# A change to a kernel

A Trainium2 kernel in raw Bass. Each change is traced through the code before it is run; then its result is given, and at the end why.

## The inputs

From the reference program:

~~~python
kernel_name = 'mk_adaln_d2_jaxref_r8_ace0a3'
~~~

The reference program's inputs, by name, type and shape:

~~~text
L0_attn_x: float32 [1, 1024, 512]
L0_attn_A_log: float32 [512, 16]
L0_attn_D: float32 [512]
L0_attn_x_proj_w: float32 [48, 512]
L0_attn_dt_proj_w: float32 [512, 16]
L0_attn_dt_proj_b: float32 [512]
L0_ffn_base_W: float32 [512, 512]
L0_ffn_base_b: float32 [512]
L0_ffn_router_W: float32 [15, 512]
L0_ffn_router_b: float32 [15]
L0_ffn_A: float32 [8, 16, 512]
L0_ffn_B: float32 [8, 512, 16]
L0_ffn_expert_map: int32 [15]
L0_c: float32 [1, 512]
L0_wmod: float32 [512, 3072]
L1_attn_w_attn: float32 [512, 1536]
L1_attn_b_attn: float32 [1536]
L1_attn_w_proj: float32 [512, 512]
L1_attn_b_proj: float32 [512]
L1_ffn_w_gate: float32 [1376, 512]
L1_ffn_w_up: float32 [1376, 512]
L1_ffn_w_down: float32 [512, 1376]
L1_c: float32 [1, 512]
L1_wmod: float32 [512, 3072]
~~~

## The kernel

This version passes the check below. Parts that the changes do not touch are left out, as marked.

~~~python
import math
from contextlib import ExitStack
import numpy as np
import concourse.bass as bass
from concourse import mybir
SQRT_HALF = 0.5 ** 0.5
P = 128
T, D = 1024, 512
NT, DC = T // P, D // P
HALF = 512
NS, RANK = 16, 16
E, R, NR = 8, 16, 15
NH, HD = 32, 16
GH = 4
NG = NH // GH
INTER = 1376
IC = (INTER + P - 1) // P
EPS = 1e-5
QK_ORDER = ((0, 0), (4, 0), (1, 0), (5, 0), (0, 1), (4, 1), (1, 1), (5, 1),
            (2, 0), (6, 0), (3, 0), (7, 0), (2, 1), (6, 1), (3, 1), (7, 1))
S_QK = 11
QK_FIRST = 2
LEAD = 12
MAGIC = 12582912.0
LOW = -3e38
ATT_K = 96
ATT_R = 3
ATT_A = 24
ATT_S = ATT_K + ATT_A
ATT_ALL = ATT_S + ATT_R
PARTS_Q = (0, 0, 1, 1, 0, 2)
PARTS_K = (0, 1, 0, 1, 2, 0)
# ... lines 33 to 36 left out
ALU = mybir.AluOpType
ACT = mybir.ActivationFunctionType
AX = mybir.AxisListType.X
UNITS = (
# ... lines 41 to 50 left out
NU = len(UNITS)
FU = NU * GH
U_A = 3
SUNITS = tuple(u for i in range(NT) for u in
               [(None, i, kb) for kb in range(i // 4 * 4, i + 1)] + [(j, i, 0) for j in range(GH) if i >= 4])
SU = len(SUNITS)
assert SU == FU
S_ALL = NG * SU
S_PRO = SU + LEAD
T_AT = 4
S_RING, S_POS, T_POS = [], [], []
# ... lines 62 to 68 left out
C_BANK, B_BANK, DA_BANK = 4, 5, 6
def program(nc, a, out):
    ctx = ExitStack()
    with ctx:
        KB = 1024
        base = 16512
        def at(name, kb, shape, dt=F32, off=0):
            return nc.alloc_sbuf_tensor_at(name, shape, dt, offset=base + int(kb * KB) + off)
# ... lines 77 to 82 left out
        def tiny(name, shape, dt=F32):
            n = int(np.prod(shape[1:])) * (2 if dt == BF16 else 4)
            t = nc.alloc_sbuf_tensor_at(name, shape, dt, offset=base + small[0])
            small[0] += (n + 31) // 32 * 32
            assert small[0] <= 30 * KB
            return t
# ... lines 89 to 94 left out
        sc = tiny("sc", [P, 2, DC])
        modc = tiny("modc", [P, 2, 6, DC])
        modt = tiny("modt", [P, 2, DC])
# ... lines 98 to 102 left out
        nA = tiny("nA", [P, DC * NS])
        dtb = tiny("dtb", [P, DC])
        Dp = tiny("Dp", [P, DC])
        bqk = tiny("bqk", [P, 8])
        state = tiny("state", [P, DC * NS])
        wrk = at("wrk", 30, [P, 512])
        F_AT, H_AT, WP_AT, G_AT = 32, 80, 96, 104
        wmod = at("wmod", F_AT, [P, DC, 6 * D])
        wg = at("wg", F_AT, [P, DC, INTER])
        wu = at("wu", F_AT, [P, DC, INTER], off=DC * INTER * 4)
        OT = at("OT", F_AT + 43, [P, T])
        hT = at("hT", H_AT, [P, DC, T])
        AO = at("AO", H_AT, [P, NT, D])
        wproj = at("wproj", WP_AT, [P, DC, D])
        wbase = at("wbase", G_AT, [P, DC, D])
        war = at("war", G_AT + 8, [P, DC, E * R + NR])
# ... lines 119 to 122 left out
        dtT = at("dtT", G_AT + 40, [P, DC, T])
        uT = at("uT", G_AT + 56, [P, DC, T])
        xn8 = at("xn8", G_AT + 56, [P, NT, D])
        RG = G_AT + 72
        xn0 = at("xn0", RG, [P, NT, D])
        sp_log = at("sp_log", G_AT + 16, [P, DC, HALF])
# ... lines 129 to 133 left out
        hs = at("hs", RG, [P, DC, HALF])
# ... lines 135 to 159 left out
        V = at("V", G_AT + 70, [P, NT, NH, 32])
# ... lines 161 to 170 left out
        AOT = at("AOT", G_AT + 54, [P, DC, T])
# ... lines 172 to 181 left out
        ps = ctx.enter_context(nc.psum_tensor("ps", [P, 8, HALF], F32))
        parts_dram = nc.dram_tensor("parts_dram", (3, 2 * D, T), BF16, kind="Internal").ap()
        sems = {}
        def sem(name):
            if name not in sems:
                sems[name] = ctx.enter_context(nc.semaphore(name))
            return sems[name]
# ... lines 189 to 203 left out
        S = sems
        block = ctx.enter_context(nc.Block())
        def half(h):
            return slice(h * HALF, (h + 1) * HALF)
        def tile(t):
            return slice(t * P, (t + 1) * P)
        def s_steps(t, k):
            early = 16 - S_QK
            return early + (S_PRO - early) * (t * DC + k + 1) // (NT * DC)
        def qk_bank(i):
            return i if i < 4 else 4 + i % 4
        def ln_bank(l, h):
            return 4 * (1 - h) if l == 0 else 4 * h
        def pj_bank(t):
            return (0, 1, 2, 6, 4, 5, 7, 6)[t]
        N_ALL = 2 * NS
        def dbx_count(n, c):
            return n * DC + c + 1 if n < NS else NS * DC + (n - NS) * (DC - 1) + c + 1
        def prep_act(n):
            return range(4 * (n - 1), min(4 * n, 7 * DC)) if 1 <= n < NS else range(0)
        PREP = ((0, 0), (0, 1), (1, 0), (2, 0), (3, 0), (0, 2), (1, 1), (2, 1), (3, 1), (0, 3), (1, 2), (2, 2), (3, 2),
                (1, 3), (2, 3), (3, 3))
        CLAMP = {4: 0, 5: 1, 8: 2, 11: 3}
        def prep_pool(n):
            return PREP[16 * (n - 3) // 12:16 * (n - 2) // 12] if 3 <= n < NS - 1 else ()
        SLOTS = {}
        for i_ in range(6):
            SLOTS[1 + i_] = ("cols", 0, 2 + i_ // 2, i_ % 2 * 2)
        for i_ in range(2):
            SLOTS[7 + i_] = ("row", 0, 5, i_)
        for i_, m_ in enumerate((12, 13, 14, 15, 17, 18, 19, 20)):
            SLOTS[m_] = ("cols", 1, (0, 1, 3, 4)[i_ // 2], i_ % 2 * 2)
        for i_ in range(4):
            SLOTS[21 + i_] = ("row", 1, (2, 5)[i_ // 2], i_ % 2)
            SLOTS[25 + i_] = ("y", None, None, i_)
        MODS = [m_ for m_ in sorted(SLOTS) if SLOTS[m_][0] != "y"]
        MOD_NO = {m_: i_ for i_, m_ in enumerate(MODS)}
        MM_L0, MM_ALL, EV_ALL = 9, 1 + len(MODS), 2 + len(MODS)
        AR_BANK = (0, 1, 4, 5)
        F0_BANK = (2, 3, 6, 7, 4, 5, 6, 7)
        def M_of(i):
            return min(P, INTER - (i % IC) * P)
        @block.sync
        def _(sp):
            def load(dst, src, s):
                sp.dma_start(dst, src).then_inc(s, 16)
            load(cc[:], a["c"], S["in_c"])
            load(x_tok[:, 0:4, :], a["x"][:, 0:4, :], S["in_x0"])
# ... lines 252 to 265 left out
            load(wlb[:], a["wlb"], S["in_lf"])
            sp.wait_ge(S["mod_mm"], MM_L0)
            for k in range(DC):
                load(wmod[:, k, :], a["wmod1"][k * P:(k + 1) * P, :], S["in_w1"])
# ... lines 270 to 280 left out
            def load_rows(s):
                for j in range(GH):
                    load(stack[s][ATT_K:ATT_S, 0, j, :].bitcast(U16), a["qconst"], S["in_att"])
                    load(stack[s][ATT_S:ATT_ALL, 1, j, :].bitcast(U16), a["kones"], S["in_att"])
# ... lines 285 to 289 left out
            def load_stack(g, pairs=(0, 1)):
                for a_ in pairs:
                    pair = slice(2 * a_, 2 * a_ + 2)
                    for o, order in ((0, PARTS_Q), (1, PARTS_K)):
                        for b, part in enumerate(order):
                            at_ = o * D + (g * GH + a_ * 2) * HD
                            load(stack[g % 3][16 * b:16 * b + 16, o, pair, :],
                                 parts_dram[part, at_:at_ + 2 * HD, :].rearrange("(h d) t -> d h t", d=HD), stk[g % 3])
                    load(stack[g % 3][ATT_K:ATT_S, 1, pair, :].bitcast(U16),
                         a["alibi"][g * GH + 2 * a_:g * GH + 2 * a_ + 2, :, :].rearrange("h r t -> r h t"), stk[g % 3])
# ... lines 300 to 311 left out
            def load_shift(g):
                sp.wait_ge(S["rt_evac"], g + 1)
                for r in range(3):
                    load(stack[g % 3][ATT_S + r:ATT_S + r + 1, 0, :, :]
                         .rearrange("o h (i c) -> o (h i) c", c=P), r3[:, r, :], rrow[g % 3])
# ... lines 317 to 336 left out
        def _(pool):
            n = [0]
            def link(ins):
                n[0] += 1
                ins.then_inc(S["pchain"], 1)
                pool.wait_ge(S["pchain"], n[0])
            pool.memset(ones[:], 1.0).then_inc(S["setup"], 1)
            link(pool.memset(mhalf[:], -0.5))
            def ln_rstd(l, h):
                pool.wait_ge(S["ln_ve"], 2 * l + h + 1)
                pool.tensor_tensor(rstd[:, 4 * h:4 * h + 4], veps[:, 4 * h:4 * h + 4], mhalf[:, 0:4], ALU.pow) \
                    .then_inc(S["ln_rstd"], 1)
            def pre_add(l, s, row):
                for t in range(NT):
                    pool.wait_ge(S["ln_norm"], NT * l + t + 1)
                    pool.tensor_tensor(x_tok[:, t, :], x_tok[:, t, :], row, ALU.add).then_inc(S[s], 1)
            ln_rstd(0, 0)
            ln_rstd(0, 1)
            def prepare(step, c):
                lg, e, dt = sp_log[:, c, :], sp_exp[:, c, :], dtT[:, c, half(1)]
                if step == 0:
                    pool.wait_ge(S["sp_w1"], c + 1)
                    pool.tensor_tensor(lg, sp_w[:, c, :], lg, ALU.subtract).then_inc(S["sp_g"], 1)
                elif step == 1:
                    pool.wait_ge(S["sp_cl"], c + 1)
                    pool.tensor_tensor(lg, e, lg, ALU.subtract).then_inc(S["pchain"], 1)
                    n[0] += 1
                elif step == 2:
                    pool.wait_ge(S["pchain"], n[0])
                    pool.tensor_tensor(dt, dt, lg, ALU.add).then_inc(S["pchain"], 1)
                    n[0] += 1
                else:
                    pool.wait_ge(S["pchain"], n[0])
                    pool.tensor_tensor(uT[:, c, half(1)], dt, hT[:, c, half(1)], ALU.mult).then_inc(S["sp_pu"], 1)
            def driven(m):
                pool.wait_ge(S["b_evac"], m - NS + 1)
                pool.tensor_tensor(dB3[m % 2], uT[:, DC - 1, half(1)], B_sb[:], ALU.mult).then_inc(S["dbx3_done"], 1)
# ... lines 374 to 402 left out
            for i in range(IC + 1):
                for part, k in ((0, i), (1, i - 1)):
                    if 0 <= k < IC:
                        M = M_of(k)
# ... lines 407 to 410 left out
        def _(act):
            n = [0]
            def link(ins):
                n[0] += 1
                ins.then_inc(S["achain"], 1)
                act.wait_ge(S["achain"], n[0])
            A_ = act.activation
            act.preload_act_table_set("natural_log_exp_and_others")
            act.wait_ge(S["in_c"], 16)
            A_(ce[:], cc[:], ACT.Exp, scale=-1.0).then_inc(S["c_exp"], 1)
            def ln_out(l, layer, jshift, jscale, halves=(0, 1)):
                for h in halves:
                    act.wait_ge(S["ln_tr"], NT * l + 4 * h + 4)
                    if h == 0 and l:
                        act.wait_ge(S["mod_ev"], EV_ALL)
                    for c in range(DC):
                        A_(hT[:, c, half(h)], ps[:, ln_bank(l, h) + c, :], ACT.Identity,
                           scale=modc[:, layer, jscale, c:c + 1], bias=modc[:, layer, jshift, c:c + 1]) \
                            .then_inc(S["ln_hT"], 1)
            act.wait_ge(S["in_misc"], 16 * 6)
            A_(nA[:], nA[:], ACT.Exp).then_inc(S["negA"], 1)
            for c in range(DC):
                A_(dgD[:, c, :], identf[:], ACT.Copy, scale=Dp[:, c:c + 1]).then_inc(S["dg"], 1)
            act.wait_ge(S["mod_mm"], 1)
            A_(modc[:, 0, 0, :], ps[:, 0, 0:DC], ACT.Copy).then_inc(S["mod_ev"], 1)
            A_(modc[:, 0, 1, :], ps[:, 0, DC:2 * DC], ACT.Copy, bias=1.0).then_inc(S["mod_ev"], 1)
            act.wait_ge(S["mod_ev"], 2)
            ln_out(0, 0, 0, 1, (0,))
            def bc_part(h, part):
                if part:
                    act.wait_ge(S["bc_sub"], 2 * h + part)
                else:
                    act.wait_ge(S["xp_in"], h + 1)
                A_(BCs[32 * part:32 * part + 32, half(h)], ps[32:64, 0, :], ACT.Copy, scale=-1.0) \
                    .then_inc(S["xp_bc" if part == 2 else "bc_part"], 1)
            def soft(c):
                src = ps[:, 4 + c, :]
                act.wait_ge(S["dt_mm"], c + 1)
                A_(sp_log[:, c, :], src, ACT.Abs, bias=dtb[:, c:c + 1]).then_inc(S["sp_a"], 1)
                act.wait_ge(S["sp_a"], c + 1)
                link(A_(sp_exp[:, c, :], sp_log[:, c, :], ACT.Exp, scale=-1.0))
                A_(sp_w[:, c, :], sp_exp[:, c, :], ACT.Copy, bias=1.0).then_inc(S["sp_w"], 1)
                A_(uT[:, c, half(0)], sp_exp[:, c, :], ACT.Square, scale=SQRT_HALF).then_inc(S["sp_e"], 1)
                act.wait_ge(S["sp_w"], c + 1)
                A_(sp_log[:, c, :], sp_w[:, c, :], ACT.Ln).then_inc(S["sp_ln"], 1)
            for part in range(3):
                bc_part(0, part)
            for c in range(DC - 1):
                soft(c)
            ln_out(0, 0, 0, 1, (1,))
            soft(DC - 1)
            def z_out(c):
                act.wait_ge(S["dt_mm"], DC + (c if c else DC))
                A_(dtT[:, c, half(1)], ps[:, c, :], ACT.Identity, bias=dtb[:, c:c + 1]).then_inc(S["sp_z"], 1)
            act.wait_ge(S["xp_mm"], 2)
            act.wait_ge(S["dt_mm"], DC)
            A_(dtin[:], ps[0:RANK, 0, :], ACT.Copy).then_inc(S["xp_in"], 1)
            bc_part(1, 0)
            z_out(1)
            bc_part(1, 1)
            z_out(2)
            bc_part(1, 2)
            act.wait_ge(S["negA"], 2)
            def prepare(i):
                c, step = i // 7, i % 7
                z, lg, e, w = dtT[:, c, half(1)], sp_log[:, c, :], sp_exp[:, c, :], sp_w[:, c, :]
                if step == 0:
                    act.wait_ge(S["sp_z"], c + 1)
                    act.wait_ge(S["sp_u"], c + 1)
                    A_(lg, z, ACT.Abs).then_inc(S["achain"], 1)
                else:
                    act.wait_ge(S["achain"], n[0])
                    if step == 1:
                        A_(e, lg, ACT.Exp, scale=-1.0).then_inc(S["achain"], 1)
                    elif step == 2:
                        A_(uT[:, c, half(1)], e, ACT.Square, scale=SQRT_HALF).then_inc(S["achain"], 1)
                    elif step == 3:
                        A_(w, e, ACT.Copy, bias=1.0).then_inc(S["achain"], 1)
                    elif step == 4:
                        A_(lg, w, ACT.Ln).then_inc(S["achain"], 1)
                    elif step == 5:
                        A_(w, w, ACT.Copy, bias=-1.0).then_inc(S["achain"], 1)
                    else:
                        A_(z, z, ACT.Relu).then_inc(S["sp_w1"], 1)
                        return
                n[0] += 1
            def slot_out(m):
                kind, layer, j, part = SLOTS[m]
                if kind == "y":
                    act.wait_ge(S["yt"], part + 1)
                    A_(x_tok[:, part, :], ps[:, C_BANK, :], ACT.Copy).then_inc(S["x0"], 1)
                    return
                act.wait_ge(S["mod_mm"], 2 + MOD_NO[m])
                if kind == "row":
                    dst = gb0 if layer == 0 else ga1 if j == 2 else gb1
                    A_(dst[:, part * D // 2:(part + 1) * D // 2], ps[:, C_BANK, 0:D // 2], ACT.Copy).then_inc(S["mod_ev"], 1)
                else:
                    f = 1.0 / 128.0 if layer == 1 and j >= 3 else 1.0
                    A_(modc[:, layer, j, part:part + 2], ps[:, C_BANK, 0:2], ACT.Copy, scale=f, bias=f if j in (1, 4) else 0.0) \
                        .then_inc(S["mod_ev"], 1)
            def copy_b(m):
                act.wait_ge(S["b_mm"], m + 1)
                if m > NS:
                    act.wait_ge(S["dbx3_done"], m - NS)
                A_(B_sb[:], ps[:, B_BANK, :], ACT.Copy).then_inc(S["b_evac"], 1)
            def copy_c(m):
                act.wait_ge(S["c_mm"], m + 1)
                if m >= 2:
                    act.wait_ge(S["hc_done"], (m - 1) * DC)
                A_(C_sb[:, m % 2, :], ps[:, C_BANK, :], ACT.Copy).then_inc(S["c_evac"], 1)
            def keep_state(i):
                m, c = i // DC, i % DC
                act.wait_ge(S["scan_done"], i + 1)
                A_(state[:, c * NS + m:c * NS + m + 1], hs[:, c, HALF - 1:HALF], ACT.Copy).then_inc(S["st_done"], 1)
            def decay(i):
                m, c = i // DC, i % DC
                h, s = m // NS, m % NS
                if m == 0:
                    act.wait_ge(S["sp_u"], c + 1)
                if m == NS:
                    act.wait_ge(S["sp_pu"], c + 1)
                if i >= 2:
                    act.wait_ge(S["scan_done"], i - 1)
                A_(ps[:, DA_BANK + c % 2, :], dtT[:, c, half(h)], ACT.Exp,
                   scale=nA[:, c * NS + s:c * NS + s + 1]).then_inc(S["da_done"], 1)
                if 0 <= i - 2 < NS * DC:
                    keep_state(i - 2)
            def y_out(h, c):
                act.wait_ge(S["sum_done"], (NS * h + NS - 1) * DC + c + 1)
                A_(dtT[:, c, half(h)], ps[:, c, :], ACT.Copy).then_inc(S["ym"], 1)
            for m in range(N_ALL):
                if m == NS:
                    copy_b(m)
                copy_c(m)
                todo = list(prep_act(m))
                for c in range(DC):
                    decay(m * DC + c)
                    if m == 0 and c < 2:
                        z_out((3, 0)[c])
                    if m == NS and c < 2:
                        y_out(0, 2 * c)
                        y_out(0, 2 * c + 1)
                    if c == 2 and m < NS and m in SLOTS:
# ... lines 554 to 560 left out
                if NS - DC <= m < NS:
                    c = m - (NS - DC)
                    act.wait_ge(S["mod_ga"], 1)
                    A_(dgA[:, c, :], identf[:], ACT.Copy, scale=modc[:, 0, 2, c:c + 1]).then_inc(S["dg"], 1)
            for c in range(DC):
                y_out(1, c)
            ln_out(1, 0, 3, 4)
            act.wait_ge(S["r_soft"], 1)
            A_(prb[:], lgt[:], ACT.Exp).then_inc(S["r_exp"], 1)
            for b in range(2):
                act.wait_ge(S["hw_tr"], 4 * b + 4)
                A_(hwT[:, half(b)], ps[:, b, :], ACT.Copy).then_inc(S["hw_evac"], 1)
            ln_out(2, 1, 0, 1, (0,))
            for i in range(16):
# ... lines 575 to 582 left out
            def evacuate(g, b):
                act.wait_ge(S["pv_done"], g * NU + (U_A + 1 if b == 0 else NU))
                if g:
                    act.wait_ge(S["ot_tr"], 2 * (g - 1) + b + 1)
                A_(OT[:, half(b)], ps[:, 6 + b, :], ACT.Copy).then_inc(S["ot_evac"], 1)
# ... lines 588 to 600 left out
            for i in range(2 * IC):
# ... lines 602 to 604 left out
                M = min(P, INTER - ib * P)
# ... lines 606 to 629 left out
        def _(pe):
            mm = pe.matmul
            def ln_transpose(l, h):
                for t in range(4 * h, 4 * h + 4):
                    pe.wait_ge(S["ln_norm"], NT * l + t + 1)
                    for c in range(DC):
                        ins = pe.transpose(ps[:, ln_bank(l, h) + c, (t % 4) * P:(t % 4 + 1) * P],
                                           (xn0[:, t, c * P:(c + 1) * P] if l == 0 else
                                            xn8[:, t, c * P:(c + 1) * P] if l == 1 else
                                            xn[:, t % 2, c * P:(c + 1) * P]), identf[:])
                    ins.then_inc(S["ln_tr"], 1)
            def mod_cols(cols, bank):
                for j in cols:
                    for c in range(DC):
                        ins = mm(ps[:, bank, j * DC + c:j * DC + c + 1], wmod[:, 0, j * D + c * P:j * D + (c + 1) * P],
                           ones[:, 0:1], start=True, stop=True)
                return ins
# ... lines 647 to 649 left out
            pe.wait_ge(S["mod_acc"], 1)
            mod_cols((0, 1), 0).then_inc(S["mod_mm"], 1)
            pe.wait_ge(S["in_l0"], 32)
            def x_proj(h):
                for kk in range(DC):
                    pe.wait_ge(S["ln_hT"], 4 * h + kk + 1)
                    ins = mm(ps[0:64, 0, :], xpw[:, kk, :], hT[:, kk, half(h)], start=(kk == 0), stop=(kk == DC - 1))
                ins.then_inc(S["xp_mm"], 1)
            def dt_proj(h, c):
                mm(ps[:, 4 * (1 - h) + c, :], dtw[:, c * P:(c + 1) * P], dtin[:], start=True, stop=True) \
                    .then_inc(S["dt_mm"], 1)
            def bc_rest(h, part):
                rows = slice(32 * part, 32 * part + 32)
                pe.wait_ge(S["bc_part"], 2 * h + part + 1)
                mm(ps[32:64, 0, :], identb[rows, rows], BCs[rows, half(h)], start=False, stop=True, skip_group_check=True) \
                    .then_inc(S["bc_sub"], 1)
            x_proj(0)
            pe.wait_ge(S["in_misc"], 16 * 6)
            pe.wait_ge(S["xp_in"], 1)
            dt_proj(0, 0)
            bc_rest(0, 0)
            dt_proj(0, 1)
            bc_rest(0, 1)
            dt_proj(0, 2)
            dt_proj(0, 3)
            pe.wait_ge(S["xp_bc"], 1)
            ln_transpose(0, 1)
            x_proj(1)
            def slot(m):
                kind, layer, j, part = SLOTS[m]
                pe.wait_ge(S["c_evac"], m + 1 if m < NS else m + 2)
                if kind == "y":
                    pe.wait_ge(S["ym"], DC)
                    pe.wait_ge(S["dg"], 2 * DC)
                    mm(ps[:, C_BANK, :], identf[:], x_tok[:, part, :], start=True, stop=False, skip_group_check=True)
                    for c in range(DC):
                        ins = mm(ps[:, C_BANK, c * P:(c + 1) * P], dtT[:, c, tile(part)], dgA[:, c, :], start=False,
                                 stop=(c == DC - 1), skip_group_check=True)
                    ins.then_inc(S["yt"], 1)
                    return
                pe.wait_ge(S["in_w1"] if layer else S["in_wb"], 16 * DC)
                if kind == "row":
                    at_ = j * D + part * D // 2
                    for kk in range(DC):
                        ins = mm(ps[:, C_BANK, 0:D // 2], sc[:, layer, kk:kk + 1].to_broadcast([P, P]),
                                 wmod[:, kk, at_:at_ + D // 2], start=(kk == 0), stop=(kk == DC - 1))
                else:
                    for o in range(2):
                        at_ = j * D + (part + o) * P
                        for kk in range(DC):
                            ins = mm(ps[:, C_BANK, o:o + 1], wmod[:, kk, at_:at_ + P], sc[:, layer, kk:kk + 1],
                                     start=(kk == 0), stop=(kk == DC - 1))
                ins.then_inc(S["mod_mm"], 1)
            def slot_read(m):
                if m in SLOTS:
                    if SLOTS[m][0] == "y":
                        pe.wait_ge(S["x0"], SLOTS[m][3] + 1)
                    else:
                        pe.wait_ge(S["mod_ev"], 3 + MOD_NO[m])
            def broadcast(m):
                h, s = m // NS, m % NS
                if s == 0:
                    pe.wait_ge(S["xp_bc"], h + 1)
                if m == 0:
                    pe.wait_ge(S["sp_rd"], DC)
                else:
                    pe.wait_ge(S["dbx_done"], dbx_count(m - 1, DC - 1 if m <= NS else DC - 2))
                    if m > NS:
                        pe.wait_ge(S["b_evac"], m - NS)
                mm(ps[:, B_BANK, :], sel[:, s:s + 1].to_broadcast([96, P]), BCs[:, half(h)],
                   start=True, stop=True).then_inc(S["b_mm"], 1)
                if m:
                    pe.wait_ge(S["c_evac"], m)
                if m <= NS:
                    slot_read(m - 1)
                elif m - 2 >= NS:
                    slot_read(m - 2)
                mm(ps[:, C_BANK, :], sel[:, s + NS:s + NS + 1].to_broadcast([96, P]), BCs[:, half(h)],
                   start=True, stop=True).then_inc(S["c_mm"], 1)
            def y_start(h, c):
                if h:
                    pe.wait_ge(S["ym"], c + 1)
                mm(ps[:, c, :], dgD[:, c, :], hT[:, c, half(h)], start=True, stop=False, skip_group_check=True)
            def turn(c):
                pe.wait_ge(S["ym"], DC + c + 1)
                for t in range(4, NT):
                    ins = mm(ps[:, t, c * P:(c + 1) * P], dtT[:, c, tile(t)], dgA[:, c, :], start=True, stop=True)
                    if c == DC - 1:
                        ins.then_inc(S["yt"], 1)
# ... lines 739 to 743 left out
            bc_rest(1, 1)
            dt_proj(1, 3)
            pe.wait_ge(S["xp_bc"], 2)
            dt_proj(1, 0)
            pe.wait_ge(S["dg"], DC)
            pe.wait_ge(S["sp_z"], DC)
            for c in range(DC):
                y_start(0, c)
            for m in range(N_ALL):
                h, s = m // NS, m % NS
                for c in range(DC):
                    if c == 0 and m in SLOTS and m < NS or c == 2 and m in SLOTS and m >= NS:
                        slot(m)
                    if c == 0 and m + 1 < N_ALL and m != NS:
                        broadcast(m + 1)
                    if c == DC - 1 and m == N_ALL - 1:
                        pe.wait_ge(S["scan_done"], N_ALL * DC)
                        pe.wait_ge(S["c_evac"], N_ALL)
                        turn(0)
                    pe.wait_ge(S["hc_done"], m * DC + c + 1)
                    mm(ps[:, c, :], identf[:], hC[:, c, :], start=False, stop=(s == NS - 1),
                       skip_group_check=True).then_inc(S["sum_done"], 1)
                if m == NS - 1:
                    broadcast(NS + 1)
                    for c in range(DC):
                        y_start(1, c)
            for c in range(1, DC):
                turn(c)
            def router(h):
                pe.wait_ge(S["ln_hT"], 12 + 4 * h)
                for t in range(4 * h, 4 * h + 4):
                    for k in range(DC):
                        ins = mm(ps[:, AR_BANK[t // 2], (t % 2) * 256:(t % 2) * 256 + E * R + NR], hT[:, k, tile(t)],
                                 war[:, k, :], start=(k == 0), stop=(k == DC - 1))
                    ins.then_inc(S["ar_mm"], 1)
            def base_out(t):
                for k in range(DC):
                    mm(ps[:, F0_BANK[t], :], hT[:, k, tile(t)], wbase[:, k, :], start=(k == 0), stop=False)
            def lora_out(t):
                mm(ps[:, F0_BANK[t], :], hwT[:, tile(t)], wlb[:], start=False, stop=True).then_inc(S["f0_mm"], 1)
            ln_transpose(1, 0)
            pe.wait_ge(S["in_lf"], 48)
# ... lines 786 to 806 left out
            def ring_free(pos):
                if pos >= 3:
                    what, k = S_RING[pos - 3]
                    if what == "S":
                        pe.wait_ge(S["m_done"], k + 1)
                    else:
                        pe.wait_ge(S["rt_evac"], k + 1)
            def shift_transpose(g):
                ring_free(T_POS[g])
                pe.wait_ge(S["r_rdy"], g + 1)
                pe.transpose(ps[0:GH * NT, T_POS[g] % 3, 0:P], rr[:], identf[:]).then_inc(S["rt_mm"], 1)
# ... lines 818 to 866 left out
            def back(g, b):
                pe.wait_ge(S["ot_evac"], 2 * g + b + 1)
                for t in range(4):
                    ins = pe.transpose(ps[:, 6 + b, tile(t)], OT[:, (4 * b + t) * P:(4 * b + t + 1) * P], identf[:])
                ins.then_inc(S["ot_tr"], 1)
# ... lines 872 to 907 left out
            AO_SETS = ((0, 0), (0, 1), (0, 2), (1, 0), (1, 1), (1, 2), (0, 3), (1, 3))
            def turn(n, bank):
                h, c = AO_SETS[n]
                for t in range(4 * h, 4 * h + 4):
                    ins = pe.transpose(ps[:, bank, tile(t % 4)], AO[:, t, c * P:(c + 1) * P], identf[:])
                ins.then_inc(S["aot_tr"], 1)
            def project(t, k):
                pe.wait_ge(S["aot_evac"], AO_SETS.index((t // 4, k)) + 1)
                ins = mm(ps[:, pj_bank(t), :], AOT[:, k, tile(t)], wproj[:, k, :], start=(k == 0), stop=(k == DC - 1),
                         skip_group_check=True)
                if k == DC - 1:
                    ins.then_inc(S["pj_mm"], 1)
# ... lines 920 to 980 left out
            for i in range(2 * IC):
# ... lines 982 to 985 left out
                M = M_of(i)
# ... lines 987 to 995 left out
            for t in range(NT):
# ... lines 997 to 999 left out
                for k in range(IC):
                    M = M_of(k)
# ... lines 1002 to 1006 left out
        def _(v):
            n = [0]
            def link(ins):
                n[0] += 1
                ins.then_inc(S["dchain"], 1)
                v.wait_ge(S["dchain"], n[0])
            ts, tt, stt = v.tensor_scalar, v.tensor_tensor, v.scalar_tensor_tensor
            def ln_stats(tiles):
                for t in tiles:
                    v.bn_stats(stats[:, t, :], x_tok[:, t, :]).then_inc(S["dchain"], 1)
                    n[0] += 1
            def ln_var(h):
                v.wait_ge(S["dchain"], n[0])
                for t in range(4 * h, 4 * h + 4):
                    v.bn_aggr(mv[:, t, :], stats[:, t, :]).then_inc(S["dchain"], 1)
                    n[0] += 1
                v.wait_ge(S["dchain"], n[0])
                ts(veps[:, 4 * h:4 * h + 4], mv[:, 4 * h:4 * h + 4, 1], EPS, None, ALU.add).then_inc(S["ln_ve"], 1)
            def ln_norm(l, h, part=(0, 4)):
                v.wait_ge(S["ln_rstd"], 2 * l + h + 1)
                for t in range(4 * h + part[0], 4 * h + part[1]):
                    if l > 1:
                        v.wait_ge(S["ln_tr"], NT * l + t - 1)
                    ts(xn0[:, t, :] if l == 0 else xn8[:, t, :] if l == 1 else xn[:, t % 2, :], x_tok[:, t, :], mv[:, t, 0:1], rstd[:, t:t + 1], ALU.subtract, ALU.mult) \
                        .then_inc(S["ln_norm"], 1)
            def gate(dst, src, tmp):
                link(ts(tmp, src, 0.0, 2.0, ALU.is_ge, ALU.mult))
                link(stt(dst, tmp, 1.0, src, ALU.subtract, ALU.mult))
                link(ts(dst, dst, 0.25, None, ALU.max))
                link(stt(dst, tmp, 1.0, dst, ALU.subtract, ALU.mult))
# ... lines 1037 to 1047 left out
            for kk in range(1, DC):
                v.wait_ge(in_wa[kk], 16)
                ins = stt(wmod[:, 0, 0:2 * D], wmod[:, kk, 0:2 * D], sc[:, 0, kk:kk + 1], wmod[:, 0, 0:2 * D], ALU.mult, ALU.add)
                if kk < DC - 1:
# ... lines 1052 to 1058 left out
            v.tensor_copy(dtin[:], ps[0:RANK, 0, :]).then_inc(S["xp_in"], 1)
            v.wait_ge(S["negA"], 1)
            v.wait_ge(S["in_misc"], 16 * 6)
            ts(bqk[:, 0:4], bqk[:, 0:4], 1.0 / HD, None, ALU.mult).then_inc(S["negA"], 1)
            ts(nA[:], nA[:], -1.0, None, ALU.mult).then_inc(S["negA"], 1)
            def arguments(c):
                v.wait_ge(S["sp_a"], c + 1)
                ts(dtT[:, c, half(0)], ps[:, 4 + c, :], dtb[:, c:c + 1], 0.0, ALU.add, ALU.max).then_inc(S["sp_rd"], 1)
            arguments(0)
            def chain(ins):
                n[0] += 1
                ins.then_inc(S["dchain"], 1)
                return n[0]
            def excess(b):
                v.wait_ge(S["sp_w"], b + 1)
                v.wait_ge(S["sp_ln"], b + 1)
                return chain(stt(sp_log[:, b, :], sp_w[:, b, :], 1.0, sp_log[:, b, :], ALU.subtract, ALU.subtract))
            arguments(1)
            ex = excess(0)
            for c in range(DC):
                lg, e, dt = sp_log[:, c, :], sp_exp[:, c, :], dtT[:, c, half(0)]
                v.wait_ge(S["sp_e"], c + 1)
                v.wait_ge(S["dchain"], ex)
                done = chain(stt(lg, lg, 0.0, uT[:, c, half(0)], ALU.max, ALU.min))
                if c < DC - 1:
                    ex = excess(c + 1)
                v.wait_ge(S["dchain"], done)
                link(tt(lg, e, lg, ALU.subtract))
                v.wait_ge(S["sp_rd"], c + 1)
                link(tt(dt, dt, lg, ALU.add))
                tt(uT[:, c, half(0)], dt, hT[:, c, half(0)], ALU.mult).then_inc(S["sp_u"], 1)
                if c + 2 < DC:
                    arguments(c + 2)
            def driven(m, c):
                h = m // NS
                if c == 0 or m == NS:
                    if h:
                        v.wait_ge(S["b_evac"], m - NS + 1)
                        if m == NS:
                            v.wait_ge(S["sp_pu"], c + 1)
                    else:
                        v.wait_ge(S["b_mm"], m + 1)
                if m == 0 and c == 0:
                    v.wait_ge(S["sp_u"], DC)
                if m:
                    v.wait_ge(S["scan_done"], (m - 1) * DC + c + 1)
                tt(dBx[:, c, :], uT[:, c, half(h)], ps[:, B_BANK, :], ALU.mult).then_inc(S["dbx_done"], 1)
            driven(0, 0)
            for m in range(N_ALL):
                h, s = m // NS, m % NS
                mine = DC if h == 0 else DC - 1
                for c in range(DC):
# ... lines 1111 to 1113 left out
                    elif c == DC - 1 and m + 1 < N_ALL:
                        driven(m + 1, 0)
                    v.wait_ge(S["da_done"], i + 1)
                    if c < mine:
                        v.wait_ge(S["dbx_done"], dbx_count(m, c))
# ... lines 1119 to 1122 left out
                    if 1 <= m <= NS:
                        v.wait_ge(S["st_done"], i - 3)
                    init = state[:, c * NS + s:c * NS + s + 1] if h else 0.0
                    v.tensor_tensor_scan(hs[:, c, :], ps[:, DA_BANK + c % 2, :],
                                         dBx[:, c, :] if c < mine else dB3[m % 2], init,
                                         ALU.mult, ALU.add).then_inc(S["scan_done"], 1)
                    if c == 2 and m == 4:
                        v.wait_ge(S["mod_ev"], 4)
                        link(ts(modt[:, 1, :], modc[:, 0, 2, :], 0.0, 2.0, ALU.is_ge, ALU.mult))
                        link(stt(modt[:, 0, :], modt[:, 1, :], 1.0, modc[:, 0, 2, :], ALU.subtract, ALU.mult))
                        link(ts(modt[:, 0, :], modt[:, 0, :], 0.25, None, ALU.max))
                        stt(modc[:, 0, 2, :], modt[:, 1, :], 1.0, modt[:, 0, :], ALU.subtract, ALU.mult) \
                            .then_inc(S["mod_ga"], 1)
                    if c == 2 and m in CLAMP:
                        cl = CLAMP[m]
                        v.wait_ge(S["sp_g"], cl + 1)
                        stt(sp_log[:, cl, :], sp_log[:, cl, :], 0.0, uT[:, cl, half(1)], ALU.max, ALU.min)                             .then_inc(S["sp_cl"], 1)
            for t in range(4):
                v.wait_ge(S["x0"], t + 1)
# ... lines 1142 to 1158 left out
            for b in range(4):
                v.wait_ge(S["ar_mm"], 2 * b + 2)
                link(tt(lgt[:, 2 * b:2 * b + 2, :],
                        ps[:, AR_BANK[b], :].rearrange("p (t c) -> p t c", t=2)[:, :, E * R:E * R + NR],
# ... lines 1163 to 1218 left out
            def value(t):
                v.wait_ge(S["v_mm"], t + 1)
                tt(V[:, t, :, 0:HD], ps[:, 4 + t % 4, :].rearrange("p (h d) -> p h d", d=HD),
                   vbc[:].rearrange("p (h d) -> p h d", d=HD), ALU.add).then_inc(S["v_done"], 1)
# ... lines 1223 to 1251 left out
            def split_shift(g):
                v.wait_ge(S["rt_mm"], g + 1)
                if g:
                    v.wait_ge(rrow[(g - 1) % 3], 16 * 3 * ((g - 1) // 3 + 1))
                pr = ps[0:GH * NT, T_POS[g] % 3, 0:P]
                v.tensor_copy(r3[:, 0, :], pr).then_inc(S["r_part"], 1)
                v.wait_ge(S["r_part"], g * 3 + 1)
                tt(rd[:], pr, r3[:, 0, :], ALU.subtract).then_inc(S["r_part"], 1)
                v.wait_ge(S["r_part"], g * 3 + 2)
                v.tensor_copy(r3[:, 1, :], rd[:]).then_inc(S["r_part"], 1)
                v.wait_ge(S["r_part"], g * 3 + 3)
                tt(r3[:, 2, :], rd[:], r3[:, 1, :], ALU.subtract).then_inc(S["rt_evac"], 1)
            def turned(n, bank):
                h, c = ((0, 0), (0, 1), (0, 2), (1, 0), (1, 1), (1, 2), (0, 3), (1, 3))[n]
                v.wait_ge(S["aot_tr"], n + 1)
                v.tensor_copy(AOT[:, c, half(h)], ps[:, bank, :]).then_inc(S["aot_evac"], 1)
            def normalise(g, b):
                v.wait_ge(S["ot_tr"], g * 2 + (b + 1))
                o = ps[:, 6 + b, :].rearrange("p (t j d) -> p t j d", t=4, d=32)
                v.reciprocal(rec[:, b, :, :], o[:, :, :, HD]).then_inc(S["rec_done"], 1)
                v.wait_ge(S["rec_done"], g * 2 + (b + 1))
                tt(AO[:, 4 * b:4 * b + 4, g * (GH * HD):(g + 1) * (GH * HD)].rearrange("p t (j d) -> p t j d", d=HD),
                   o[:, :, :, 0:HD], rec[:, b, :, :].unsqueeze(3).to_broadcast([P, 4, GH, HD]), ALU.mult) \
                    .then_inc(S["ao_done"], 1)
# ... lines 1276 to 1323 left out
            def trunc(y, s, M, sgn_sem, sgn_count, dst):
                link(ts(f_a[0:M, s, :].bitcast(I32), y.bitcast(I32), 0x7FFFFFFF, None, ALU.bitwise_and))
                link(ts(f_m[0:M, s, :], f_a[0:M, s, :], MAGIC, None, ALU.add))
                link(stt(f_a[0:M, s, :], f_m[0:M, s, :], MAGIC, f_a[0:M, s, :], ALU.subtract, ALU.subtract))
                link(stt(f_m[0:M, s, :], f_a[0:M, s, :], 0.0, f_m[0:M, s, :], ALU.is_gt, ALU.subtract))
                v.wait_ge(sgn_sem, sgn_count)
                return stt(dst, f_m[0:M, s, :], MAGIC, f_s[0:M, s, :], ALU.add, ALU.mult)
            for i in range(2 * IC):
                h, ib, s = i // IC, i % IC, i % 2
                M = M_of(i)
# ... lines 1334 to 1351 left out
def bf16_bits(x):
    b = np.ascontiguousarray(x, dtype=np.float32).view(np.uint32)
    return ((b + 0x7FFF + ((b >> 16) & 1)) >> 16).astype(np.uint16)
def bf16_value(b):
    return (b.astype(np.uint32) << 16).view(np.float32)
def alibi_slopes():
    cp2 = 2 ** math.floor(math.log2(NH))
    b = 2 ** (-2 ** (-(math.log2(cp2) - 3)))
    return (b ** np.arange(1, cp2 + 1, dtype=np.float32)).astype(np.float32)
def constants():
    def three(x):
        h = bf16_bits(x)
        m = bf16_bits(x - bf16_value(h))
        return h, m, bf16_bits(x - bf16_value(h) - bf16_value(m))
# ... lines 1366 to 1372 left out
        for n, part in enumerate(three(sl[:, None] * (j - (b * P + 64)).astype(np.float32)[None, :])):
            alibi[:, 3 * b + n, :] = part
    return {
        "ident": np.eye(P, dtype=np.float32), "identb": bf16_bits(np.eye(P)),
        "sel": bf16_bits(-np.tile(np.eye(2 * NS), (3, 1))),
        "negm": bf16_bits(np.where(p[:, None] > p[None, :], -1e38, 0.0)),
        "qconst": bf16_bits(qconst), "kones": bf16_bits(np.ones((ATT_R, T))), "alibi": alibi,
        "eidx": np.tile(np.arange(E, dtype=np.float32)[None, :, None], (P, 1, NR)),
    }
def kernel(**inp):
# ... lines 1383 to 1386 left out
    cols = lambda x: c(x.reshape(-1, P).T)
# ... lines 1388 to 1392 left out
    arrays = dict(
# ... lines 1394 to 1397 left out
        D=cols(g["L0_attn_D"]), dt_b=cols(g["L0_attn_dt_proj_b"]),
        xpw=xpw, dtw=c(g["L0_attn_dt_proj_w"].T),
        wbase=c(g["L0_ffn_base_W"].T), base_b=c(g["L0_ffn_base_b"]),
        war=c(np.concatenate([g["L0_ffn_A"].reshape(E * R, D), g["L0_ffn_router_W"]], axis=0).T),
# ... lines 1402 to 1409 left out
    aps = {k: nc.dram_tensor(f"in_{k}", x.shape, mybir.dt.from_np(x.dtype), kind="ExternalInput").ap()
           for k, x in arrays.items()}
    out = nc.dram_tensor("out_x", (T, D), F32, kind="ExternalOutput").ap()
# ... lines 1413 to 1416 left out
~~~

## The check

Each version is built for the chip and then run in the instruction-level simulator with its race detector on. The run must end, and the outputs must be finite and agree with the reference within bounds. A version can fail by a data race, a semaphore race, a deadlock, NaN or inf, wrong values, a read of memory that it has not written, or a refusal by the build. The simulator fills memory that was never written with NaN and refuses most reads of bytes that still belong to an earlier tile.

## Change 1, to the kernel above

~~~diff
--- before.py
+++ after.py
@@ -227,8 +227,8 @@
         def prep_pool(n):
             return PREP[16 * (n - 3) // 12:16 * (n - 2) // 12] if 3 <= n < NS - 1 else ()
         SLOTS = {}
-        for i_ in range(6):
-            SLOTS[1 + i_] = ("cols", 0, 2 + i_ // 2, i_ % 2 * 2)
+        for i_ in range(4):
+            SLOTS[3 + i_] = ("cols", 0, 3 + i_ // 2, i_ % 2 * 2)
         for i_ in range(2):
             SLOTS[7 + i_] = ("row", 0, 5, i_)
         for i_, m_ in enumerate((12, 13, 14, 15, 17, 18, 19, 20)):
@@ -238,7 +238,7 @@
             SLOTS[25 + i_] = ("y", None, None, i_)
         MODS = [m_ for m_ in sorted(SLOTS) if SLOTS[m_][0] != "y"]
         MOD_NO = {m_: i_ for i_, m_ in enumerate(MODS)}
-        MM_L0, MM_ALL, EV_ALL = 9, 1 + len(MODS), 2 + len(MODS)
+        MM_L0, MM_ALL, EV_ALL = 8, 2 + len(MODS), 3 + len(MODS)
         AR_BANK = (0, 1, 4, 5)
         F0_BANK = (2, 3, 6, 7, 4, 5, 6, 7)
         def M_of(i):
@@ -443,25 +443,53 @@
                     act.wait_ge(S["xp_in"], h + 1)
                 A_(BCs[32 * part:32 * part + 32, half(h)], ps[32:64, 0, :], ACT.Copy, scale=-1.0) \
                     .then_inc(S["xp_bc" if part == 2 else "bc_part"], 1)
+            def magnitude(c):
+                act.wait_ge(S["dt_mm"], c + 1)
+                A_(sp_log[:, c, :], ps[:, 4 + c, :], ACT.Abs, bias=dtb[:, c:c + 1]).then_inc(S["sp_a"], 1)
             def soft(c):
-                src = ps[:, 4 + c, :]
-                act.wait_ge(S["dt_mm"], c + 1)
-                A_(sp_log[:, c, :], src, ACT.Abs, bias=dtb[:, c:c + 1]).then_inc(S["sp_a"], 1)
                 act.wait_ge(S["sp_a"], c + 1)
                 link(A_(sp_exp[:, c, :], sp_log[:, c, :], ACT.Exp, scale=-1.0))
                 A_(sp_w[:, c, :], sp_exp[:, c, :], ACT.Copy, bias=1.0).then_inc(S["sp_w"], 1)
                 A_(uT[:, c, half(0)], sp_exp[:, c, :], ACT.Square, scale=SQRT_HALF).then_inc(S["sp_e"], 1)
                 act.wait_ge(S["sp_w"], c + 1)
                 A_(sp_log[:, c, :], sp_w[:, c, :], ACT.Ln).then_inc(S["sp_ln"], 1)
-            for part in range(3):
-                bc_part(0, part)
-            for c in range(DC - 1):
+            bc_part(0, 0)
+            magnitude(0)
+            bc_part(0, 1)
+            soft(0)
+            bc_part(0, 2)
+            for c in range(1, DC - 1):
+                magnitude(c)
                 soft(c)
             ln_out(0, 0, 0, 1, (1,))
+            magnitude(DC - 1)
+            act.wait_ge(S["mod_mm"], 2)
+            A_(modc[:, 0, 2, :], ps[:, C_BANK, 0:DC], ACT.Copy).then_inc(S["mod_ev"], 1)
             soft(DC - 1)
             def z_out(c):
                 act.wait_ge(S["dt_mm"], DC + (c if c else DC))
                 A_(dtT[:, c, half(1)], ps[:, c, :], ACT.Identity, bias=dtb[:, c:c + 1]).then_inc(S["sp_z"], 1)
+            def keep_states(m, c):
+                act.wait_ge(S["scan_done"], m * DC + c + 2)
+                at_ = state[:].rearrange("p (c s) -> p c s", s=NS)
+                A_(at_[:, c:c + 2, m:m + 1], hs[:, c:c + 2, HALF - 1:HALF], ACT.Copy).then_inc(S["st_done"], 2)
+            def decay(i):
+                m, c = i // DC, i % DC
+                h, s = m // NS, m % NS
+                if m == 0:
+                    act.wait_ge(S["sp_u"], c + 1)
+                    act.wait_ge(S["sp_rd"], DC)
+                if m == NS:
+                    act.wait_ge(S["sp_pu"], c + 1)
+                if i >= 2:
+                    act.wait_ge(S["scan_done"], i - 1)
+                A_(ps[:, DA_BANK + c % 2, :], dtT[:, c, half(h)], ACT.Exp,
+                   scale=nA[:, c * NS + s:c * NS + s + 1]).then_inc(S["da_done"], 1)
+                if c % 2 and 0 <= i - 3 < NS * DC:
+                    keep_states((i - 3) // DC, (i - 3) % DC)
+            act.wait_ge(S["negA"], 2)
+            decay(0)
+            decay(1)
             act.wait_ge(S["xp_mm"], 2)
             act.wait_ge(S["dt_mm"], DC)
             A_(dtin[:], ps[0:RANK, 0, :], ACT.Copy).then_inc(S["xp_in"], 1)
@@ -470,7 +498,6 @@
             bc_part(1, 1)
             z_out(2)
             bc_part(1, 2)
-            act.wait_ge(S["negA"], 2)
             def prepare(i):
                 c, step = i // 7, i % 7
                 z, lg, e, w = dtT[:, c, half(1)], sp_log[:, c, :], sp_exp[:, c, :], sp_w[:, c, :]
@@ -500,7 +527,7 @@
                     act.wait_ge(S["yt"], part + 1)
                     A_(x_tok[:, part, :], ps[:, C_BANK, :], ACT.Copy).then_inc(S["x0"], 1)
                     return
-                act.wait_ge(S["mod_mm"], 2 + MOD_NO[m])
+                act.wait_ge(S["mod_mm"], 3 + MOD_NO[m])
                 if kind == "row":
                     dst = gb0 if layer == 0 else ga1 if j == 2 else gb1
                     A_(dst[:, part * D // 2:(part + 1) * D // 2], ps[:, C_BANK, 0:D // 2], ACT.Copy).then_inc(S["mod_ev"], 1)
@@ -518,23 +545,6 @@
                 if m >= 2:
                     act.wait_ge(S["hc_done"], (m - 1) * DC)
                 A_(C_sb[:, m % 2, :], ps[:, C_BANK, :], ACT.Copy).then_inc(S["c_evac"], 1)
-            def keep_state(i):
-                m, c = i // DC, i % DC
-                act.wait_ge(S["scan_done"], i + 1)
-                A_(state[:, c * NS + m:c * NS + m + 1], hs[:, c, HALF - 1:HALF], ACT.Copy).then_inc(S["st_done"], 1)
-            def decay(i):
-                m, c = i // DC, i % DC
-                h, s = m // NS, m % NS
-                if m == 0:
-                    act.wait_ge(S["sp_u"], c + 1)
-                if m == NS:
-                    act.wait_ge(S["sp_pu"], c + 1)
-                if i >= 2:
-                    act.wait_ge(S["scan_done"], i - 1)
-                A_(ps[:, DA_BANK + c % 2, :], dtT[:, c, half(h)], ACT.Exp,
-                   scale=nA[:, c * NS + s:c * NS + s + 1]).then_inc(S["da_done"], 1)
-                if 0 <= i - 2 < NS * DC:
-                    keep_state(i - 2)
             def y_out(h, c):
                 act.wait_ge(S["sum_done"], (NS * h + NS - 1) * DC + c + 1)
                 A_(dtT[:, c, half(h)], ps[:, c, :], ACT.Copy).then_inc(S["ym"], 1)
@@ -544,7 +554,8 @@
                 copy_c(m)
                 todo = list(prep_act(m))
                 for c in range(DC):
-                    decay(m * DC + c)
+                    if m or c >= 2:
+                        decay(m * DC + c)
                     if m == 0 and c < 2:
                         z_out((3, 0)[c])
                     if m == NS and c < 2:
@@ -669,11 +680,19 @@
             dt_proj(0, 0)
             bc_rest(0, 0)
             dt_proj(0, 1)
+            dt_proj(0, 2)
             bc_rest(0, 1)
-            dt_proj(0, 2)
             dt_proj(0, 3)
             pe.wait_ge(S["xp_bc"], 1)
             ln_transpose(0, 1)
+            pe.wait_ge(S["in_wb"], 16 * DC)
+            pe.wait_ge(S["sp_a"], 1)
+            pe.wait_ge(S["sp_rd"], 1)
+            for c in range(DC):
+                for kk in range(DC):
+                    ins = mm(ps[:, C_BANK, c:c + 1], wmod[:, kk, 2 * D + c * P:2 * D + (c + 1) * P], sc[:, 0, kk:kk + 1],
+                             start=(kk == 0), stop=(kk == DC - 1))
+            ins.then_inc(S["mod_mm"], 1)
             x_proj(1)
             def slot(m):
                 kind, layer, j, part = SLOTS[m]
@@ -705,7 +724,7 @@
                     if SLOTS[m][0] == "y":
                         pe.wait_ge(S["x0"], SLOTS[m][3] + 1)
                     else:
-                        pe.wait_ge(S["mod_ev"], 3 + MOD_NO[m])
+                        pe.wait_ge(S["mod_ev"], 4 + MOD_NO[m])
             def broadcast(m):
                 h, s = m // NS, m % NS
                 if s == 0:
@@ -720,6 +739,8 @@
                    start=True, stop=True).then_inc(S["b_mm"], 1)
                 if m:
                     pe.wait_ge(S["c_evac"], m)
+                else:
+                    pe.wait_ge(S["mod_ev"], 3)
                 if m <= NS:
                     slot_read(m - 1)
                 elif m - 2 >= NS:
@@ -747,15 +768,17 @@
             dt_proj(1, 0)
             pe.wait_ge(S["dg"], DC)
             pe.wait_ge(S["sp_z"], DC)
-            for c in range(DC):
+            y_start(0, 0)
+            broadcast(1)
+            for c in range(1, DC):
                 y_start(0, c)
             for m in range(N_ALL):
                 h, s = m // NS, m % NS
                 for c in range(DC):
                     if c == 0 and m in SLOTS and m < NS or c == 2 and m in SLOTS and m >= NS:
                         slot(m)
-                    if c == 0 and m + 1 < N_ALL and m != NS:
-                        broadcast(m + 1)
+                    if c == 0 and 1 < m and m + 1 < N_ALL and m != NS or c == DC - 1 and m == 0:
+                        broadcast(m + 1 if m else 2)
                     if c == DC - 1 and m == N_ALL - 1:
                         pe.wait_ge(S["scan_done"], N_ALL * DC)
                         pe.wait_ge(S["c_evac"], N_ALL)
@@ -770,12 +793,13 @@
             for c in range(1, DC):
                 turn(c)
             def router(h):
-                pe.wait_ge(S["ln_hT"], 12 + 4 * h)
-                for t in range(4 * h, 4 * h + 4):
-                    for k in range(DC):
+                for k in range(DC):
+                    pe.wait_ge(S["ln_hT"], 9 + 4 * h + k)
+                    for t in range(4 * h, 4 * h + 4):
                         ins = mm(ps[:, AR_BANK[t // 2], (t % 2) * 256:(t % 2) * 256 + E * R + NR], hT[:, k, tile(t)],
-                                 war[:, k, :], start=(k == 0), stop=(k == DC - 1))
-                    ins.then_inc(S["ar_mm"], 1)
+                                 war[:, k, :], start=(k == 0), stop=(k == DC - 1), skip_group_check=True)
+                        if k == DC - 1:
+                            ins.then_inc(S["ar_mm"], 1)
             def base_out(t):
                 for k in range(DC):
                     mm(ps[:, F0_BANK[t], :], hT[:, k, tile(t)], wbase[:, k, :], start=(k == 0), stop=False)
@@ -1073,13 +1097,20 @@
                 v.wait_ge(S["sp_w"], b + 1)
                 v.wait_ge(S["sp_ln"], b + 1)
                 return chain(stt(sp_log[:, b, :], sp_w[:, b, :], 1.0, sp_log[:, b, :], ALU.subtract, ALU.subtract))
+            ex = excess(0)
             arguments(1)
-            ex = excess(0)
             for c in range(DC):
                 lg, e, dt = sp_log[:, c, :], sp_exp[:, c, :], dtT[:, c, half(0)]
                 v.wait_ge(S["sp_e"], c + 1)
                 v.wait_ge(S["dchain"], ex)
                 done = chain(stt(lg, lg, 0.0, uT[:, c, half(0)], ALU.max, ALU.min))
+                if c == DC - 2:
+                    v.wait_ge(S["mod_ev"], 3)
+                    link(ts(modt[:, 1, :], modc[:, 0, 2, :], 0.0, 2.0, ALU.is_ge, ALU.mult))
+                    link(stt(modt[:, 0, :], modt[:, 1, :], 1.0, modc[:, 0, 2, :], ALU.subtract, ALU.mult))
+                    link(ts(modt[:, 0, :], modt[:, 0, :], 0.25, None, ALU.max))
+                    stt(modc[:, 0, 2, :], modt[:, 1, :], 1.0, modt[:, 0, :], ALU.subtract, ALU.mult) \
+                        .then_inc(S["mod_ga"], 1)
                 if c < DC - 1:
                     ex = excess(c + 1)
                 v.wait_ge(S["dchain"], done)
@@ -1126,13 +1157,6 @@
                     v.tensor_tensor_scan(hs[:, c, :], ps[:, DA_BANK + c % 2, :],
                                          dBx[:, c, :] if c < mine else dB3[m % 2], init,
                                          ALU.mult, ALU.add).then_inc(S["scan_done"], 1)
-                    if c == 2 and m == 4:
-                        v.wait_ge(S["mod_ev"], 4)
-                        link(ts(modt[:, 1, :], modc[:, 0, 2, :], 0.0, 2.0, ALU.is_ge, ALU.mult))
-                        link(stt(modt[:, 0, :], modt[:, 1, :], 1.0, modc[:, 0, 2, :], ALU.subtract, ALU.mult))
-                        link(ts(modt[:, 0, :], modt[:, 0, :], 0.25, None, ALU.max))
-                        stt(modc[:, 0, 2, :], modt[:, 1, :], 1.0, modt[:, 0, :], ALU.subtract, ALU.mult) \
-                            .then_inc(S["mod_ga"], 1)
                     if c == 2 and m in CLAMP:
                         cl = CLAMP[m]
                         v.wait_ge(S["sp_g"], cl + 1)
~~~

### Trace

1. Hunks in order.
- SLOTS loses keys 1, 2 (the gate columns j=2 of layer 0); MM_L0 goes 9→8, MM_ALL and EV_ALL gain 1 over a shorter MODS.
- ACT: soft is split into magnitude and soft, interleaved with bc_part; a new copy of ps[:, C_BANK, 0:4] to modc[:,0,2,:] (mod_mm≥2, mod_ev +1); decay moves up with an added sp_rd≥4 wait; keep_states copies two columns, st_done +2; decay(0), decay(1) run early; the negA wait moves up.
- slot_out waits 3+MOD_NO; the loop skips decay for m=0, c<2.
- PE: dt_proj(0,2) goes before bc_rest(0,1); 16 new matmuls into bank 4 (waits in_wb, sp_a, sp_rd; mod_mm +1).
- slot_read waits 4+MOD_NO; broadcast(0) waits mod_ev≥3.
- broadcast(1) comes after y_start(0,0); the broadcast condition in the m loop is rewritten.
- router: k outermost, banks AR_BANK, ln_hT per k, ar_mm.
- DVE: excess(0) before arguments(1); the gate block moves from m=4 to c=2 of the prologue, waiting mod_ev≥3.

2. Slot counts. Old MODS has 6+2+8+4=20 entries, new has 18. mod_mm total: 1+1+18=20=MM_ALL. Layer-0 slots are keys 3..8, six of them, so 2+6=8=MM_L0. mod_ev total: 2+1+18=21=EV_ALL. Slot 3 has MOD_NO 0: its matmul makes mod_mm 3 (wait 3), its copy makes mod_ev 4 (wait 4). These counts agree.

3. New bank 4 matmuls. Bank 4 holds dt_proj(0,0); its readers are magnitude(0) (sp_a 1) and arguments(0) (sp_rd 1), and PE waits for both. Four groups share bank 4, but each finishes its four kk steps before the next `start=True`, which clears bits only; the data stays. ACT reads it behind mod_mm≥2; broadcast(0) overwrites it behind mod_ev≥3. This closes.

4. Early decay. decay(0) writes bank 6, decay(1) bank 7. ACT's magnitude(2), magnitude(3) read those banks; DVE's arguments are covered by `act.wait_ge(S["sp_rd"], DC)`. magnitude(3) completion is covered by `act.wait_ge(S["sp_a"], c + 1)` in soft(3). sp_rd=4 comes from arguments(3) at DVE c=1, which needs sp_a≥4 from magnitude(3), issued before. The DVE gate at c=2 needs mod_ev 3, issued on ACT before soft(3). No cycle here. negA≥2 is the same wait value as before, moved earlier.

5. keep_states. i=3: i-3=0, keep_states(0,0), waits scan_done≥2, st_done→2. i=5: (0,2), waits 4, st_done→4. Last: i=65, (15,2), st_done→64. DVE at i=4 waits st_done≥1, at i=6 ≥3; met after decay(3) and decay(5). decay(5) needs scan_done 4 only. At i=67 the wait is 64, met at i=65. The pairs cover the columns overwritten.

6. Broadcast schedule on PE. Condition: `c == 0 and 1 < m and m + 1 < N_ALL and m != NS or c == DC - 1 and m == 0`, call `broadcast(m + 1 if m else 2)`.
- Before the loop: broadcast(0) in lines 739–743, which are left out; b_mm≥1 is needed by driven(0,0). Then broadcast(1).
- m=0, c=3: broadcast(2).
- m=1: `1 < m` is false and m≠0, so nothing.
- m=2, c=0: broadcast(3); and so on to m=15: broadcast(16), then broadcast(17) after it; m=17: 18; m=30: 31.
Every index 0..31 is issued once, so b_mm and c_mm totals hold.

7. Does broadcast(2) at m=0, c=3 block? It waits `dbx_done ≥ dbx_count(1, 3)` = 1·4+3+1 = 8, meaning driven(1,3) has finished. At that point PE has issued the sums for m=0, c=0..2 only, so sum_done is at most 3; the sum for (0,3) stands behind broadcast(2). driven(1,3) waits `scan_done ≥ (m-1)*DC+c+1` = 4, and driven(1,0), before it on DVE, waits b_mm≥2. On DVE, driven(m, c+1) appears to be issued at step (m, c) (line 1111–1113 is left out; the printed elif issues driven(m+1,0) at c=3). So driven(1,3) lies at step (1,2), after scan(1,0) and scan(1,1), i=4 and 5.

8. What scan(1,0), scan(1,1) need. da_done 5 and 6: ACT issues copy_c(1) (c_mm≥2, given by broadcast(1); no hc wait for m<2), then decay(4), decay(5) on scan_done 3, 4. z_out(3), z_out(0) precede and are needed by PE's sp_z wait, already passed. st_done 1 and 2 come from i=3. Lines 1119–1122 are left out; scan(1,c) overwrites hs[:, c], whose reader forms hC (hc_done, producer not printed). For c=0,1 that needs hc(0,0), hc(0,1), which depend on scan and c_evac 1, not on PE's sum (0,3). hC(1,c) would need sum_done c+1≤3 for c≤2, available. A cycle would need sum_done 4 before driven(1,3), which no printed line shows. broadcast(2) then waits c_evac≥2, given by copy_c(1). copy_c(2) waits hc_done 4, which needs no later PE work. No deadlock follows from printed lines.

9. Router order. For h=0, t=0,1 write bank AR_BANK[0]=0 at columns 0..142 and 256..398, all 128 partitions; t=2,3 write bank 1. New issue order per bank 0: k=0: t=0 start, t=1 start; k=1: t=0, t=1 without start; k=2; k=3.
The Trainium skill, page "PSUM — Partial Sum Buffer", states that a first_mm matmul clears the written-bits of the whole 2 KiB bank on the quadrants it writes, and that two open groups in one bank × quadrant cannot both use it.
- (k=0,t=0): clears bank 0 bits, writes and sets columns 0..142.
- (k=0,t=1): clears bank 0 bits again, including columns 0..142, sets 256..398.
- (k=1,t=0): bits clear, so it overwrites; the k=0 product for t=0 is lost.
- k=2,3 accumulate. Odd t gets all four terms; even t (0,2,4,6) gets only k=1..3.
`skip_group_check=True` switches off the group check on these matmuls, and the simulator follows the bits. A quarter of the contraction over D is missing from the router logits and LoRA activations of half the tokens. The values stay finite.

10. Router waits. ln_hT 9+4h+k: ln_out(0) gives 1..8, ln_out(1) gives 9..12 for h=0 and 13..16 for h=1, chunk k at 9+4h+k. ar_mm counts 1..4 follow t order at k=3; DVE reads bank 0 at ar_mm≥2, when t=0,1 are done and PE writes only bank 1. No collision.

11. Remaining: bc_rest(0,1) accumulates into bank 0 without start; dt_proj(0,2) writes bank 6, a different bank, so its clear does not reach it. bc_part(0,1) after magnitude(0) needs bc_sub 1, which needs only bc_part 1. broadcast(1) after y_start(0,0) waits dbx_done 4 from driven(0,3), which needs no y_start. excess(0) before arguments(1) needs only sp_w and sp_ln 1.

12. Weighing. The lost k=0 term in banks 0, 1, 4, 5 is certain on every schedule and reaches the output through expert routing and lora_out. A deadlock at broadcast(2) or a race in the moved scan prologue is possible only through lines left out and is not shown. The forecast is a run that ends with finite outputs that differ from the reference.

Verdict before the run: it gives wrong values (chance of passing: 7 in 100).

### Result

The version failed with a data race.

~~~text
PsumBankConflict: PSUM bank conflict (core 0): PE WRITE(ps) and the earlier Activation READ(ps) both use PSUM bank 1, partitions 0-31, and nothing orders them: the earlier instruction is Activation instruction #320 and engine PE is only synchronized with Activation instructions through #319.
Prior Instruction I-1825 : ACT Activation out=[dt.float32@hT_78_set+1024:[[4096, 128], [1, 512]]] in=[dt.float32@ps_set+512:[[4096, 128], [1, 512]], dt.float32@modc_61_set+13:[[48, 128], [1, 1]], dt.float32@modc_61_set+17:[[48, 128], [1, 1]], 0] func=ActivationFunctionType.Identity  update:S[ln_hT]++1
Current Instruction I-3672 :  PE Matmult out=[dt.float32@ps_set+512:[[4096, 128], [1, 143]]] in=[dt.float32@war_82_set:[[572, 128], [1, 143]], dt.float32@hT_78_set+256:[[4096, 128], [1, 128]]] start_tensor_calc=True stop_tensor_calc=False tile_size=(128, 128) tile_position=(0, 0) 
~~~

## Trying a fix

The message pairs ACT's Identity read of `ps_set+512`, bank 1 (I-1825, Activation #320), with PE's 143-column matmul into bank 1 (I-3672), start set and `hT_78_set+256`: `router(0)`, k=0, t=2. In `ln_out(1, 0, 3, 4)` chunk c reads bank c and brings `ln_hT` to 9+c, so PE's wait for 9 covers chunk 0 through #319 only. The new per-k wait guards `hT`, yet k=0 already writes both `AR_BANK` banks; `router(1)` repeats this with banks 4, 5 and count 13. The repair must wait for chunk 1, count 10 or 14, before k=0, which keeps k outermost. The same loop has step 9's separate fault: the odd tile's start clears the even tile's bits. One start per bank mends it.

~~~diff
--- before.py
+++ after.py
@@ -795,8 +795,8 @@
             def router(h):
                 for k in range(DC):
-                    pe.wait_ge(S["ln_hT"], 9 + 4 * h + k)
+                    pe.wait_ge(S["ln_hT"], 9 + 4 * h + max(k, 1))
                     for t in range(4 * h, 4 * h + 4):
                         ins = mm(ps[:, AR_BANK[t // 2], (t % 2) * 256:(t % 2) * 256 + E * R + NR], hT[:, k, tile(t)],
-                                 war[:, k, :], start=(k == 0), stop=(k == DC - 1), skip_group_check=True)
+                                 war[:, k, :], start=(k == 0 and t % 2 == 0), stop=(k == DC - 1), skip_group_check=True)
                         if k == DC - 1:
                             ins.then_inc(S["ar_mm"], 1)
~~~

Counts 10 and 14 place both bank reads before the first writes, while banks 2, 3, 6 and 7 are not touched by `router`. The even tile's start clears the bank; the odd tile then overwrites its disjoint columns at k=0 and both accumulate for k=1 to 3. Totals of `ln_hT` and `ar_mm` stay. The remaining risk is a later fault that the stop hid, or one in a left-out line; a pass is the likelier end. Chance of passing: 87 in 100.

The patched version passed the check.

The run confirms both edits together; the patched version was not run on a chip. No run tested the start edit alone. The patch cures the race and keeps k outermost. It gives up a little overlap: at k=0 the two tiles of bank 0 (bank 4 for h=1) now also wait for chunk 1, though their bank is free at count 9 (13). A wait placed before tile `4 * h + 2` would keep it.

## Why change 1 failed

The rule is in the message and in the Trainium skill, page "PSUM — Partial Sum Buffer": two engines on one bank and quadrant need a semaphore between them. Before the change, `pe.wait_ge(S["ln_hT"], 12 + 4 * h)` released the output banks together with the inputs. A chip could be harmed: that page gives a collision error and wrong reads if the two are on the bank at the same time, and with no order the matmul can overwrite 143 columns before ACT reads them.

The trace in hindsight. Step 10 went wrong: "chunk k at 9+4h+k ... No collision." Its counts are right, but it treated ln_hT only as the guard of the input `hT[:, k, tile(t)]` and tested the output banks only against the later DVE reader. It assumed that banks 0 and 1 were free when the router starts. Setting `ps[:, ln_bank(l, h) + c, :]` in `ln_out` (banks 0..3, then 4..7) beside `AR_BANK = (0, 1, 4, 5)` would have shown the gap.

Step 9's lost k=0 term for even t follows from the PSUM page and stands. No run showed it: the race stopped the first one, and the patched version mends both at once. Step 12 went wrong in forecasting from it a run that ends with wrong values; the lost term would show only in the final comparison, after this conflict. The counts in steps 2, 5 and 6 recount correctly.

To carry over. When one wait before a matmul block is split into per-chunk waits and the loops are reordered, list for each matmul the PSUM bank it writes and the count at which the other engines' earlier reads and writes of that bank have finished. The old wait may have released the output banks as well as the inputs.
